# A change to a kernel

A Trainium2 kernel in raw Bass. Each change is traced through the code before it is run; then its result is given, and at the end why.

## The inputs

From the reference program:

~~~python
kernel_name = 'mk_early_fusion_d2_tok_img1024_r4_232fd7'
~~~

The reference program's inputs, by name, type and shape:

~~~text
x: float32 [16, 3, 96, 96]
txt: float32 [16, 128, 256]
L0_tok_cls_token: float32 [1, 1, 256]
L0_tok_cls_pos_embedding: float32 [1, 1, 256]
L0_tok_ln1_g: float32 [768]
L0_tok_ln1_b: float32 [768]
L0_tok_W: float32 [768, 256]
L0_tok_bias: float32 [256]
L0_tok_ln2_g: float32 [256]
L0_tok_ln2_b: float32 [256]
L0_attn_wq: float32 [256, 256]
L0_attn_wk_a: float32 [64, 256]
L0_attn_wk_b: float32 [256, 64]
L0_attn_wv_a: float32 [64, 256]
L0_attn_wv_b: float32 [256, 64]
L0_attn_wo: float32 [256, 256]
L0_ffn_w_red: float32 [256, 16]
L0_ffn_wg: float32 [8, 16]
L0_ffn_w1: float32 [8, 256, 1024]
L0_ffn_b1: float32 [8, 1024]
L0_ffn_w2: float32 [8, 1024, 256]
L0_ffn_b2: float32 [8, 256]
L1_attn_Wqk: float32 [256, 128]
L1_attn_bqk: float32 [128]
L1_attn_gamma: float32 [2, 128]
L1_attn_beta: float32 [2, 128]
L1_attn_Wv: float32 [256, 256]
L1_attn_bv: float32 [256]
L1_attn_rel_emb: float32 [32, 1]
L1_ffn_router_w: float32 [256, 8]
L1_ffn_router_b: float32 [8]
L1_ffn_w1: float32 [8, 256, 1024]
L1_ffn_b1: float32 [8, 1024]
L1_ffn_w2: float32 [8, 1024, 256]
L1_ffn_b2: float32 [8, 256]
~~~

## The kernel

This version passes the check below. Parts that the changes do not touch are left out, as marked.

~~~python
import math
from contextlib import ExitStack
import numpy as np
import concourse.bass as bass
from concourse import mybir
ALU = mybir.AluOpType
ACT = mybir.ActivationFunctionType
AX = mybir.AxisListType
F32 = mybir.dt.float32
F16 = mybir.dt.float16
BF16 = mybir.dt.bfloat16
I32 = mybir.dt.int32
EPS = 1e-5
B, D = 16, 256
PATCH, HP, NTXT = 768, 6, 128
NPATCH = HP * HP
SEQ = 1 + NPATCH + NTXT
TOK = B * SEQ
TP, NT = 120, 22
PT, NPT = 2 * NPATCH, B // 2
KP = PATCH // 128
HALF = NT // 2
DK = D // 128
NH, HD = 16, 16
LAT = 64
MAIN, REM = 128, SEQ - 128
PAIR = 2 * SEQ
REM_B = 64
NU = NH // 2
OW = HD + 1
E, F, GD = 8, 1024, 16
FK = F // 128
SLOT = 128
SLOT_TILES = (TOK + E * (SLOT - 1)) // SLOT
SLOTS = SLOT_TILES * SLOT
TOPK = 512
# ... lines 37 to 39 left out
def tokenise(nc, sem, m, d):
    with ExitStack() as ctx:
        def sb(name, shape, dt=F32):
            return ctx.enter_context(nc.sbuf_tensor(name, shape, dt))
# ... lines 44 to 46 left out
        xT = sb("patches_T", [128, 2, KP, PT])
        w = sb("tok_w", [128, KP, D])
        gb = sb("ln1_gb", [128, 2, KP])
        rows = sb("tok_rows", [PT, 3, D])
# ... lines 51 to 65 left out
        small_in, w_in = sem("tok_small_in"), sem("tok_w_in")
        eps_set, psum_zero = sem("tok_eps_set"), sem("psum_zeroed")
        st1_done, mv1_done, std1_done, rstd1_done = (sem(n) for n in ("st1", "mv1", "std1", "rstd1"))
        xn_ready, xp_ready, xg_ready, xT_ready, y_ready, tok_ready = (
# ... lines 70 to 73 left out
        ps = m.ps
# ... lines 75 to 77 left out
        with nc.Block() as block:
# ... lines 79 to 127 left out
            def _(pool):
# ... lines 129 to 141 left out
                off = gb[:, 1, :].unsqueeze(2).to_broadcast([128, KP, PT])
# ... lines 143 to 147 left out
            def _(act):
                act.wait_ge(eps_set, 1)
                act.wait_ge(mv1_done, NPT)
                act.activation(std[:], mv[:, :, 1], ACT.Sqrt, bias=eps[:, 0:1]).then_inc(std1_done, 1)
                act.wait_ge(mv2_done, NPT)
                act.activation(std2[:], mv2[:, :, 1], ACT.Sqrt, bias=eps[:, 0:1]).then_inc(std2_done, 1)
            @block.vector
            def _(dve):
# ... lines 156 to 200 left out
                with dve.Fori(0, NPT) as j:
                    row = tok[:, bass.ds(j, 1), :].rearrange("p a k -> p (a k)")
# ... lines 203 to 208 left out
def normalise(nc, sem, m, tag):
    with ExitStack() as ctx:
        def sb(name, shape, dt=F32):
            return ctx.enter_context(nc.sbuf_tensor(name + tag, shape, dt))
# ... lines 213 to 219 left out
        ps = m.ps
        with nc.Block() as block:
# ... lines 222 to 242 left out
            def _(pe):
                for t in range(NT):
                    pe.wait_ge(xn_ready, t + 1)
                    if t >= 4:
                        pe.wait_ge(xT_ready, t - 3)
                    for c in range(DK):
                        last = pe.transpose(ps[:, t % 4, c * TP:(c + 1) * TP], m.xn[:, t, c * 128:(c + 1) * 128],
                                            m.ident[0:TP, 0:TP])
                    last.then_inc(xp_ready, 1)
            @block.scalar
            def _(act):
                act.wait_ge(eps_set, 1)
                for g in range(2):
                    act.wait_ge(mv_done, (g + 1) * HALF)
                    act.activation(std[:, g * HALF:(g + 1) * HALF], mv[:, g * HALF:(g + 1) * HALF, 1], ACT.Sqrt,
                                   bias=eps[:, 0:1]).then_inc(std_done, 1)
                for t in range(NT):
                    act.wait_ge(xp_ready, t + 1)
                    act.copy(m.xT[:, :, t * TP:(t + 1) * TP],
                             ps[:, t % 4, 0:DK * TP].rearrange("p (c t) -> p c t", c=DK)).then_inc(xT_ready, 1)
def attend0(nc, sem, m, d):
    with ExitStack() as ctx:
        def sb(name, shape, dt=F32):
            return ctx.enter_context(nc.sbuf_tensor(name, shape, dt))
# ... lines 267 to 283 left out
        ps = m.ps
        S, T, O, QB, KB = 0, 2, 4, 6, 7
# ... lines 286 to 292 left out
        with nc.Block() as block:
            @block.tensor
            def _(pe):
# ... lines 296 to 319 left out
                def scores(t, n, u):
                    if u == 0:
                        pe.wait_ge(kd_ready, t + 1)
                        pe.wait_ge(qd_ready, t + 1)
                    pe.wait_ge(exps_done, t * NU + u + 1)
                    c, pr = u // 4, u % 4
                    pe.matmul(ps[:, S + u % 2, 0:2 * SEQ], q[:, n, c, 0:MAIN],
                              kd[:, n, c, 2 * pr:2 * pr + 2].rearrange("p h t -> p (h t)"), start=True, stop=True)
                    pe.matmul(ps[:, S + u % 2, 2 * SEQ:3 * SEQ], qd[:, n, c, pr].rearrange("p a t -> p (a t)"),
                              k[:, n, c, :], start=True, stop=True).then_inc(s_ready, 1)
# ... lines 330 to 335 left out
                def weigh_values(t, n, u):
                    bank, at = O + u // 4, (u % 4) * 4 * OW
# ... lines 338 to 389 left out
            def _(dve):
# ... lines 391 to 402 left out
                def keep_v(t, n):
# ... lines 404 to 406 left out
                    vb = v[:, n].rearrange("p u s (a w) -> p u s a w", a=4)
# ... lines 408 to 452 left out
            def _(pool):
                pool.memset(qd[:], 0.0).then_inc(qd_blank, 1)
                pool.wait_ge(qd_blank, 1)
                def split_heads(t, n):
                    mask = m.head_mask[:]
# ... lines 458 to 473 left out
            def _(act):
# ... lines 475 to 485 left out
                def out_back(t):
# ... lines 487 to 489 left out
                    for ab in range(2):
                        c0 = 256 + ab * (128 + REM_B)
                        last = act.copy(m.xT[:, ab, bass.ds(t * SEQ + MAIN, REM)], ps[:, KB, c0:c0 + REM])
                    last.then_inc(oT_done, 1)
                def step(t, n, first, last):
                    for u in range(NU):
                        act.wait_ge(max_ready, t * NU + u + 1)
                        for s in range(3):
                            x = act.activation(p[:, u % 2, :, s], ps[:, S + u % 2, s * SEQ:(s + 1) * SEQ], ACT.Exp,
                                               bias=nmax[:, u % 2, s:s + 1])
# ... lines 500 to 510 left out
def project0(nc, sem, m, d):
    y_ready, y_added = sem("wo_ready"), sem("wo_added")
    ps = m.ps
    with nc.Block() as block:
        @block.sync
        def _(sp):
            for e in range(E):
                sp.dma_start(m.w2[:, e], d["w2"][e].rearrange("(c p) n -> p c n", p=128)).then_inc(m.expert_in, 16)
        @block.tensor
        def _(pe):
            for t in range(NT):
                if t >= 2:
                    pe.wait_ge(y_added, t - 1)
                for c in range(DK):
                    last = pe.matmul(ps[0:TP, t % 2, 0:D], m.xT[:, c, t * TP:(t + 1) * TP], m.wo[:, c, :],
                                     start=(c == 0), stop=(c == DK - 1))
                last.then_inc(y_ready, 1)
        @block.vector
        def _(dve):
            with dve.Fori(0, NT // 2) as i:
                for n in range(2):
                    t = i * 2 + n
                    dve.wait_ge(y_ready, i * 2 + n + 1)
                    dve.tensor_tensor(m.h[:, bass.ds(t, 1), :], m.h[:, bass.ds(t, 1), :],
                                      ps[0:TP, n, 0:D].unsqueeze(1), ALU.add).then_inc(y_added, 1)
def build(nc, d, out, upto=99):
    with ExitStack() as ctx:
        def sb(name, shape, dt=F32):
            return ctx.enter_context(nc.sbuf_tensor(name, shape, dt))
# ... lines 540 to 542 left out
        def sem(name):
            handle = nc.alloc_semaphore(name)
            stage_sems.append(handle)
            return handle
        m = Mem()
        m.ps = ctx.enter_context(nc.psum_tensor("psum", [128, 8, 512], F32))
        m.h0 = nc.dram_tensor("h0", [TOK, D], F32).ap()
        m.xs = nc.dram_tensor("expert_rows", [SLOTS, D], F32).ap()
        m.ident = sb("ident", [128, 128])
        m.h = sb("h", [TP, NT, D])
        m.xT = sb("xT", [128, DK, TOK])
# ... lines 554 to 556 left out
        m.w1 = sb("w1", [128, E, DK, F])
        m.expert_loads = [(m.w1[:, e], d["w1"][e].rearrange("(c p) f -> p c f", p=128)) for e in range(E)]
        if True:
# ... lines 560 to 594 left out
            m.w2 = sb("w2", [128, E, FK, D])
            project0(nc, sem, m, d)
        m.ys = nc.dram_tensor("expert_outs", [SLOTS, D], F32).ap()
        m.relv = nc.dram_tensor("rel_values", [128, 512], F32).ap()
# ... lines 599 to 607 left out
                normalise(nc, sem, m, "_1")
                route0(nc, sem, esb, m, d)
            experts0(nc, sem, m, d)
            with nc.sbuf_tensor("expert_rows_back", [TP, NT, D], F32) as back:
                m.back = back
                combine0(nc, sem, m)
        nc.clear_and_free_semaphores(stage_sems)
        nc.all_engine_barrier()
        stage_sems.clear()
        with nc.sbuf_tensor("xn_2", [TP, NT, D], F32) as xn:
# ... lines 618 to 624 stand in the diff
        m.row1 = sb("row1", [128, E * 4], I32)
        with nc.sbuf_tensor("xn_3", [TP, NT, D], F32) as xn:
            m.xn = xn
            normalise(nc, sem, m, "_3")
            scores1(nc, sem, m, d, out)
        choose1(nc, sem, m, d)
        experts1(nc, sem, m, d, out)
def route0(nc, sem, sb, m, d):
    with ExitStack() as ctx:
        def tmp(name, shape, dt=F32):
# ... lines 635 to 649 left out
        before = tmp("before", [TP, TP])
# ... lines 651 to 673 left out
        ps = m.ps
        with nc.Block() as block:
            @block.sync
            def _(sp):
                loads = [(w_red[:], d["w_red"].rearrange("(c p) n -> p c n", p=128)), (wg[:], d["wg"]),
                         (iota8[:], d["iota8"].to_broadcast([TP, E])),
                         (rows128[:], d["rows128"].to_broadcast([TP, 21])),
                         (tiles_j[:], d["tiles_j"]), (keep[:], d["keep"].unsqueeze(0).to_broadcast([TP, E, NT])),
                         (before[:], d["before"]), (spread[:], d["spread16"]), (diag[:], d["diag_mask"])]
                for dst, src in loads:
                    sp.dma_start(dst, src).then_inc(tabs_in, 16)
            @block.tensor
            def _(pe):
                pe.wait_ge(tabs_in, 16 * 9)
                pe.wait_ge(wgn, 1)
                pe.transpose(ps[0:GD, 7, 0:E], wg2[:], m.ident[0:E, 0:E]).then_inc(wg_ps, 1)
# ... lines 690 to 713 left out
            def _(act):
                act.wait_ge(wgsum, 1)
                act.activation(wgs[:, 1:2], wgs[:, 0:1], ACT.Sqrt).then_inc(wgrt, 1)
                act.wait_ge(red_ps, 1)
                act.copy(red[:], ps[0:TP, 0, 0:NT * GD]).then_inc(red_sb, 1)
                act.wait_ge(red_ps, 2)
                act.copy(redT[:], ps[:, 1, 0:3 * TP].rearrange("p (g t) -> p g t", g=3)).then_inc(red_sb, 1)
                act.wait_ge(step, 2)
                act.activation(z[:], z[:], ACT.Exp).then_inc(exps, 1)
            @block.vector
            def _(dve):
                dve.memset(ones[:], 1.0)
                dve.wait_ge(tabs_in, 16 * 9)
                dve.tensor_tensor(wg2[:], wg[:], wg[:], ALU.mult).then_inc(wgsq, 1)
# ... lines 728 to 732 left out
                dve.reciprocal(wgs[:, 3:4], wgs[:, 2:3]).then_inc(wgrc, 1)
                dve.wait_ge(wgrc, 1)
                dve.tensor_scalar(wg2[:], wg[:], wgs[:, 3:4], None, ALU.mult).then_inc(wgn, 1)
# ... lines 736 to 738 left out
                dve.tensor_tensor(wgd[:], ps[:, 7, 64:64 + E].unsqueeze(1).to_broadcast([128, 8, E]), diag[:],
                                  ALU.mult).then_inc(wgd_sb, 1)
# ... lines 741 to 747 left out
                dve.tensor_tensor(eq[:], lps, over(mx[:]), ALU.is_equal).then_inc(step, 1)
                dve.wait_ge(step, 3)
                i8 = iota8[:].unsqueeze(1).to_broadcast([TP, NT, E])
                dve.tensor_tensor(eq[:], eq[:], i8, ALU.mult).then_inc(step, 1)
# ... lines 752 to 754 left out
                dve.tensor_tensor(oh[:], over(first[:]), i8, ALU.is_equal).then_inc(step, 1)
# ... lines 756 to 795 left out
            def _(pool):
                pool.wait_ge(slots_ready, 1)
                pool.wait_ge(m.zero_out, 16)
                for t in range(NT):
                    pool.indirect_dma_start(m.xs, bass.IndirectOffsetOnAxis(m.slot[:, t:t + 1], 0),
                                            m.xn[:, t, :], None).then_inc(scattered, 16)
                pool.wait_ge(scattered, 16 * NT)
def experts0(nc, sem, m, d):
    with ExitStack() as ctx:
# ... lines 805 to 810 left out
        xT = tmp("e0_xT", [128, 2, DK, SLOT])
# ... lines 812 to 815 left out
        xp_ready, xT_ready, u_ready, u_sb, up_ready, hT_ready, y_ready, y_sb = (
            sem("e0_" + n) for n in ("xp", "xT", "u", "u_sb", "up", "hT", "y", "y_sb"))
        ps = m.ps
        XB, UB, TB, YB = 0, 1, 3, 5
# ... lines 820 to 825 left out
        with nc.Block() as block:
            @block.sync
            def _(sp):
                sp.dma_start(b1T[:], d["b1T"]).then_inc(b_in, 16)
                sp.dma_start(b2[:], d["b2"].unsqueeze(0).to_broadcast([128, E, D])).then_inc(b_in, 16)
                for n in range(2):
                    sp.dma_start(x[:, n:n + 1, :], xs_t[:, n:n + 1, :]).then_inc(x_in[n], 16)
                with sp.Fori(0, SLOT_TILES // 2 - 1) as i:
                    for n in range(2):
                        sp.wait_ge(xp_ready, i * 2 + n + 1)
                        sp.dma_start(x[:, n:n + 1, :], xs_t[:, bass.ds(i * 2 + n + 2, 1), :]).then_inc(x_in[n], 16)
            @block.tensor
            def _(pe):
# ... lines 839 to 862 left out
                def down(j, n):
                    e = expert_of(pe, j)
                    pe.wait_ge(hT_ready, j * 2 + 2)
                    pe.wait_ge(y_sb, j + 1)
# ... lines 867 to 870 left out
                    last.then_inc(y_ready, 1)
# ... lines 872 to 888 left out
            def _(act):
                act.sem_inc(y_sb, 2)
# ... lines 891 to 903 left out
            def _(dve):
                dve.wait_ge(b_in, 32)
                def turned_x(n, count):
                    dve.wait_ge(xp_ready, count)
                    dve.tensor_copy(xT[:, n], ps[:, XB, 0:256].rearrange("p (c t) -> p c t", c=DK)).then_inc(xT_ready, 1)
# ... lines 909 to 912 left out
                def finish(j, n, stored):
                    e = expert_of(dve, j)
                    dve.wait_ge(y_ready, j + 1)
                    if stored is not None:
                        dve.wait_ge(y_out, stored)
                    dve.tensor_tensor(y[:, n:n + 1, :], ps[:, YB + n, 0:D].unsqueeze(1), b2[:, bass.ds(e, 1), :],
                                      ALU.add).then_inc(y_sb, 1)
# ... lines 920 to 938 left out
            def _(pool):
                with pool.Fori(0, SLOT_TILES // 2) as i:
                    for n in range(2):
                        pool.wait_ge(y_sb, i * 2 + n + 3)
                        pool.dma_start(ys_t[:, bass.ds(i * 2 + n, 1), :], y[:, n:n + 1, :]).then_inc(y_out, 16)
                pool.wait_ge(y_out, 16 * SLOT_TILES)
def combine0(nc, sem, m):
    gathered, added = sem("c0_gathered"), sem("c0_added")
    with nc.Block() as block:
        @block.gpsimd
        def _(pool):
            for t in range(NT):
                pool.indirect_dma_start(m.back[:, t, :], None, m.ys,
                                        bass.IndirectOffsetOnAxis(m.slot[:, t:t + 1], 0)).then_inc(gathered, 16)
        @block.vector
        def _(dve):
            dve.wait_ge(gathered, 16 * NT)
            with dve.Fori(0, NT) as t:
                row = m.h[:, bass.ds(t, 1), :].rearrange("p a k -> p (a k)")
                dve.scalar_tensor_tensor(row, m.back[:, bass.ds(t, 1), :].rearrange("p a k -> p (a k)"),
                                         m.gate[:, bass.ds(t, 1)], row, ALU.mult, ALU.add).then_inc(added, 1)
def attend1(nc, sem, m, d):
# ... lines 961 to 1000 stand in the diff
                loads = [(wqk[:], d["wqk"].rearrange("(c p) n -> p c n", p=128)),
                         (wv[:], d["wv"].rearrange("(c p) n -> p c n", p=128)), (cst[:], d["a1_cst"]),
                         (bv[:], d["bv"].to_broadcast([128, D])), (rel1[:], d["rel_emb"]),
                         (buckets[:], d["buckets"]), (mask[:], d["mask1"])]
                for dst, src in loads:
                    sp.dma_start(dst, src).then_inc(w_in, 16)
# ... lines 1007 to 1018 stand in the diff
            @block.tensor
# ... lines 1020 to 1149 stand in the diff
            return ctx.enter_context(nc.sbuf_tensor(name, shape, dt))
        rw = tmp("router_w", [128, DK, E])
        rb = tmp("router_b", [TP, E])
        mx = tmp("s1_max", [TP, NT])
        rsum = tmp("s1_rsum", [TP, NT])
        z = tmp("s1_z", [TP, NT, E])
        ld, lg_ps, step, exps = sem("s1_in"), sem("s1_lg"), sem("s1_step"), sem("s1_exps")
        rows_out = sem("s1_rows_out")
        ps = m.ps
        with nc.Block() as block:
            @block.sync
            def _(sp):
                sp.dma_start(rw[:], d["router_w"].rearrange("(c p) n -> p c n", p=128)).then_inc(ld, 16)
                sp.dma_start(rb[:], d["router_b"].to_broadcast([TP, E])).then_inc(ld, 16)
                sp.dma_start(m.xrows.rearrange("(t p) d -> p t d", p=TP), m.xn[:]).then_inc(rows_out, 16)
                sp.dma_start(out.rearrange("(t p) d -> p t d", p=TP), m.h[:]).then_inc(rows_out, 16)
                sp.wait_ge(rows_out, 32)
            @block.tensor
            def _(pe):
                pe.wait_ge(ld, 32)
                for t in range(NT):
                    for c in range(DK):
                        last = pe.matmul(ps[0:TP, 0, t * E:(t + 1) * E], m.xT[:, c, t * TP:(t + 1) * TP],
                                         rw[:, c, :], start=(c == 0), stop=(c == DK - 1))
                last.then_inc(lg_ps, 1)
            @block.scalar
            def _(act):
                act.wait_ge(step, 3)
                act.activation(z[:], z[:], ACT.Exp).then_inc(exps, 1)
            @block.vector
            def _(dve):
# ... lines 1181 to 1183 left out
                dve.tensor_tensor(z[:], ps[0:TP, 0, 0:NT * E].rearrange("p (t e) -> p t e", e=E),
                                  rb[:].unsqueeze(1).to_broadcast([TP, NT, E]), ALU.add).then_inc(step, 1)
# ... lines 1186 to 1192 left out
                dve.reciprocal(rsum[:], mx[:]).then_inc(step, 1)
                dve.wait_ge(step, 5)
                dve.tensor_tensor(m.score[:], z[:], over(rsum[:]), ALU.mult)
def choose1(nc, sem, m, d):
    with ExitStack() as ctx:
# ... lines 1198 to 1207 left out
        before = tmp("before_c1", [TP, TP])
# ... lines 1209 to 1231 left out
        ps = m.ps
# ... lines 1233 to 1239 left out
        with nc.Block() as block:
            @block.sync
            def _(sp):
                for dst, src in [(bits[:], d["bits"]), (before[:], d["before"]),
                                 (keep[:], d["keep"].unsqueeze(0).to_broadcast([TP, E, NT])),
                                 (tilerow[:], d["tile_row"]), (iota[:], d["iota128"].to_broadcast([TP, 128]))]:
                    sp.dma_start(dst, src).then_inc(ld, 16)
            @block.vector
            def _(dve):
# ... lines 1249 to 1253 left out
                with dve.Fori(0, NB) as i:
# ... lines 1255 to 1262 left out
                    dve.scalar_tensor_tensor(ok[:], ps[0:TP, 0, 0:E], float(TOPK),
                                             bits[:, bass.ds(i, 1)].to_broadcast([TP, E]),
                                             ALU.is_ge, ALU.mult).then_inc(c_ok, 1)
# ... lines 1266 to 1270 left out
                dve.tensor_tensor(eq[:], m.score[:], tf, ALU.is_equal).then_inc(step, 1)
# ... lines 1272 to 1274 left out
                dve.tensor_scalar(need[:], ps[0:TP, 1, 0:E], -1.0, float(TOPK), ALU.mult, ALU.add).then_inc(step, 1)
                def prefix(bank, at):
                    dve.tensor_copy(cs[:], by_tile(ps[0:TP, bank, 0:NE]).rearrange("p t e -> p e t")).then_inc(step, 1)
                    dve.wait_ge(step, at + 1)
                    dve.tensor_tensor_scan(incl[:].rearrange("p e t -> p (e t)"), keep[:].rearrange("p e t -> p (e t)"),
                                           cs[:].rearrange("p e t -> p (e t)"), 0.0, ALU.mult, ALU.add).then_inc(step, 1)
# ... lines 1281 to 1336 left out
            def _(pe):
# ... lines 1338 to 1349 left out
                pe.matmul(ps[:, 6, 0:E * 20], zeros[:, 0:128], zeros[:, 0:E * 20], start=True, stop=False,
                          skip_group_check=True)
# ... lines 1352 to 1360 left out
                pe.matmul(ps[:, 6, 0:E * 20], zeros[:, 0:128], zeros[:, 0:E * 20], start=False, stop=True,
                          skip_group_check=True).then_inc(found_ps, 1)
def experts1(nc, sem, m, d, out):
    with ExitStack() as ctx:
# ... lines 1365 to 1370 left out
        xT = tmp("e1_xT", [128, DK, TOPK])
# ... lines 1372 to 1375 left out
        xp_ready, xT_ready, h_ready, hT_ready, y_ready, ysum_ready, y_sb, added = (
            sem("e1_" + n) for n in ("xp", "xT", "h", "hT", "y", "ysum", "y_sb", "added"))
        ps = m.ps
        HB, XB, YB = 0, 4, 6
        w_in = m.ring_in
        with nc.Block() as block:
            @block.sync
            def _(sp):
                sp.dma_start(b1T[:], d["b1T_1"]).then_inc(b_in, 16)
                sp.dma_start(b2[:], d["b2_1"].unsqueeze(0).to_broadcast([128, E, D])).then_inc(b_in, 16)
                with sp.Fori(0, E // 2 - 1) as i:
                    for n in range(2):
                        sp.wait_ge(h_ready, i * 2 * FK + (n + 1) * FK)
                        sp.dma_start(m.w1[:, n:n + 1], d["w1_1"].rearrange("e (c p) f -> p e c f", p=128)
                                     [:, bass.ds(i * 2 + n + 2, 1)]).then_inc(w_in[n], 16)
                        sp.wait_ge(y_ready, i * 2 * NS + (n + 1) * NS)
                        sp.dma_start(m.w2[:, n:n + 1], d["w2_1"].rearrange("e (c p) f -> p e c f", p=128)
                                     [:, bass.ds(i * 2 + n + 2, 1)]).then_inc(w_in[n], 16)
            @block.gpsimd
            def _(pool):
# ... lines 1396 to 1402 left out
                for e in range(E):
                    if e >= 1:
                        pool.wait_ge(added, 16 * NS * e)
                    for s in range(NS):
                        pool.wait_ge(y_sb, e * NS + s + 1)
                        c = e * NS + s
                        pool.indirect_dma_start(out, bass.IndirectOffsetOnAxis(m.row1[:, c:c + 1], 0),
                                                y[:, e % 2, s, :], None, compute_op=ALU.add).then_inc(added, 16)
# ... lines 1411 to 1413 left out
                pool.wait_ge(added, 16 * NS * E)
            @block.tensor
            def _(pe):
                with pe.Fori(0, E // 2) as i:
                    for n in range(2):
# ... lines 1419 to 1425 left out
                        pe.wait_ge(w_in[n], i * 32 + 32)
# ... lines 1427 to 1434 left out
                        for s in range(NS):
# ... lines 1436 to 1439 left out
                            last.then_inc(y_ready, 1)
            @block.scalar
            def _(act):
                act.sem_inc(hT_ready, 4)
                act.wait_ge(b_in, 32)
                with act.Fori(0, E // 2) as i:
                    for n in range(2):
                        for f in range(FK):
                            act.wait_ge(h_ready, i * 2 * FK + n * FK + f + 1)
                            act.activation(hT[:, f, :], ps[:, HB + f % 4, :], ACT.Relu,
                                           bias=b1T[:, bass.ds(i * 2 + n, 1), f]).then_inc(hT_ready, 1)
            @block.vector
            def _(dve):
                dve.sem_inc(ysum_ready, 2)
                dve.wait_ge(b_in, 32)
                with dve.Fori(0, E // 2) as i:
                    for n in range(2):
                        for c in range(DK):
                            dve.wait_ge(xp_ready, i * 4 + n * 2 + c + 1)
                            dve.tensor_copy(xT[:, c, :], ps[:, XB + c, :]).then_inc(xT_ready, 1)
                        for s in range(NS):
                            k = n * NS + s
                            dve.wait_ge(y_ready, i * 2 * NS + k + 1)
                            dve.tensor_tensor(ysum[:, s % 2:s % 2 + 1], ps[:, YB + s % 2, 0:D].unsqueeze(1),
                                              b2[:, bass.ds(i * 2 + n, 1)], ALU.add).then_inc(ysum_ready, 1)
                            dve.wait_ge(ysum_ready, i * 2 * NS + k + 3)
                            dve.wait_ge(added, i * 32 * NS)
                            dve.tensor_scalar(y[:, n, s, :], ysum[:, s % 2, :],
                                              m.gate1[:, bass.ds((i * 2 + n) * NS + s, 1)], None, ALU.mult)\
                               .then_inc(y_sb, 1)
def layouts(inputs):
    f32 = np.float32
    g = {n: np.asarray(a) for n, a in inputs.items()}
    x = g["x"].reshape(B, 3, HP, 16, HP, 16).transpose(0, 2, 4, 3, 5, 1).reshape(B * NPATCH, PATCH)
    inv = (1.0 / 10000.0 ** (np.arange(0, HD, 2, dtype=f32) / f32(HD))).astype(f32)
    ang = np.repeat(np.arange(NH, dtype=f32)[:, None] * inv[None, :], 2, 1).reshape(-1)
    sign = np.where(np.arange(D) % 2, 1, -1)
    scale = np.array([[0.25], [1.0]], f32)
    cos, sin = (np.cos(ang) * scale).astype(f32), (np.sin(ang) * sign * scale).astype(f32)
    swap = np.arange(D) ^ 1
    rem_mask = np.zeros((128, 4), f32)
    rem_mask[0:3 * REM:3, 0] = 1
    rem_mask[1:3 * REM:3, 1] = 1
    rem_mask[2:3 * REM:3, 2:4] = 1
    head_mask = (np.arange(128)[:, None] // HD == np.arange(8)[None]).astype(f32)
    o_order = np.concatenate([(2 * u + ab) * HD + np.arange(HD) for ab in range(2) for u in range(NU)])
    yy, xx = np.meshgrid(np.arange(HP), np.arange(HP), indexing="ij")
    omega = (1.0 / 10000.0 ** (np.arange(D // 4, dtype=f32) / f32(D // 4 - 1))).astype(f32)
    yy, xx = yy.reshape(-1, 1).astype(f32) * omega, xx.reshape(-1, 1).astype(f32) * omega
    pos = np.concatenate([np.sin(xx), np.cos(xx), np.sin(yy), np.cos(yy)], 1).astype(f32)
    n = np.maximum(np.arange(512) - (SEQ - 1), 0)
    large = 16 + (np.log(np.maximum(n, 1).astype(f32) / 16) / math.log(128 / 16) * 16).astype(np.int32)
# ... lines 1492 to 1498 stand in the diff
        "patches": x, "txt": g["txt"], "ident": np.eye(128, dtype=f32),
        "ln1_gb": np.stack([gb(g["L0_tok_ln1_g"]), gb(g["L0_tok_ln1_b"])], 1),
        "tok_bias": g["L0_tok_bias"][None], "ln2_g": g["L0_tok_ln2_g"][None], "ln2_b": g["L0_tok_ln2_b"][None],
        "pos": np.concatenate([pos, pos], 0), "cls": g["L0_tok_cls_token"][0],
        "cls_pos": g["L0_tok_cls_pos_embedding"][0], "tok_w": g["L0_tok_W"],
        "wq": g["L0_attn_wq"].T, "wq_swap": g["L0_attn_wq"][swap].T,
        "wlat": np.concatenate([g["L0_attn_wk_a"].T, g["L0_attn_wv_a"].T], 1),
        "wkb": g["L0_attn_wk_b"].T, "wkb_swap": g["L0_attn_wk_b"][swap].T, "head_mask": head_mask,
        "wvb": g["L0_attn_wv_b"].T, "wo": g["L0_attn_wo"].T[o_order],
        "rot_cos": cos, "rot_sin": sin, "rem_mask": rem_mask,
        "w1": g["L0_ffn_w1"], "w2": g["L0_ffn_w2"], "w_red": g["L0_ffn_w_red"], "wg": g["L0_ffn_wg"],
        "b1T": g["L0_ffn_b1"].reshape(E, FK, 128).transpose(2, 0, 1).reshape(128, E * FK), "b2": g["L0_ffn_b2"],
        "iota8": (np.arange(E, dtype=f32) - E)[None], "rows128": (np.arange(21, dtype=f32) * 128)[None],
        "tiles_j": np.arange(SLOT_TILES, dtype=f32)[None],
        "keep": np.tile(np.arange(NT) > 0, (E, 1)).astype(f32),
        "spread16": np.tile(np.eye(GD, dtype=f32), (1, 8)),
        "diag_mask": np.repeat(np.eye(8, dtype=f32), GD, 0)[:, :, None] * np.ones((1, 1, E), f32),
        "before": np.triu(np.ones((TP, TP), f32), 1),
        "wqk": g["L1_attn_Wqk"], "wv": g["L1_attn_Wv"], "bv": g["L1_attn_bv"][None],
        "a1_cst": np.stack([g["L1_attn_bqk"], *g["L1_attn_gamma"], *g["L1_attn_beta"]], 1),
        "rel_emb": g["L1_attn_rel_emb"], "buckets": buckets, "mask1": mask1,
        "router_w": g["L1_ffn_router_w"], "router_b": g["L1_ffn_router_b"][None],
        "bits": np.tile((1 << np.arange(29, -1, -1)).astype(np.int32), (TP, 1)),
# ... lines 1522 to 1538 left out
~~~

## The check

Each version is built for the chip and then run in the instruction-level simulator with its race detector on. The run must end, and the outputs must be finite and agree with the reference within bounds. A version can fail by a data race, a semaphore race, a deadlock, NaN or inf, wrong values, a read of memory that it has not written, or a refusal by the build. The simulator fills memory that was never written with NaN and refuses most reads of bytes that still belong to an earlier tile. The race detector takes semaphore waits and drains, with what follows from them, as order. Queue order serves between TensorE's matmuls and transposes, except in the row-tile case below; on another engine it does not order a compute instruction's write after an earlier compute instruction's read, whatever the distance. It also counts as data races, when nothing orders them, two engines on one PSUM bank and 32-partition quadrant, reads included; two matmuls from different row tiles of one tiling mode into one bank and quadrant; and two Pool instructions in which different Q7 cores both read or both write the same 16 partitions, the cores being counted from each operand's start partition. A wait on an engine's compute instruction covers its earlier compute instructions. Most reads of SBUF or PSUM bytes last written under another tensor's name are refused, padding included.

## Change 1, to the kernel above

~~~diff
--- before.py
+++ after.py
@@ -618,7 +618,6 @@
             m.xn = xn
             normalise(nc, sem, m, "_2")
         attend1(nc, sem, m, d)
-        residual1(nc, sem, m)
         m.xrows = nc.dram_tensor("normed_rows", [TOK, D], F32).ap()
         m.score = sb("score", [TP, NT, E])
         m.gate1 = sb("gate1", [128, E * 4])
@@ -961,40 +960,42 @@
     with ExitStack() as ctx:
         def sb(name, shape, dt=F32):
             return ctx.enter_context(nc.sbuf_tensor(name, shape, dt))
+        PAIRS = B // 2
+        W = PAIR + REM
         wqk = sb("a1_wqk", [128, DK, 128])
         wv = sb("a1_wv", [128, DK, D])
         cst = sb("a1_cst", [128, 5])
         bv = sb("a1_bv", [128, D])
         rel1 = sb("a1_rel1", [32, 1])
         rel = sb("a1_rel", [32, 128])
-        rel_wide = sem("a1_rel_wide")
         buckets = sb("a1_buckets", [32, 512])
         relv = sb("a1_relv", [128, 512])
-        mask = sb("a1_mask", [128, SEQ + REM])
-        bias = sb("a1_bias", [128, SEQ + REM])
-        xp = sb("a1_x", [128, DK, PAIR])
-        pre = sb("a1_pre", [128, PAIR])
-        qk = sb("a1_qk", [128, PAIR])
-        q = sb("a1_q", [128, PAIR])
-        k = sb("a1_k", [128, PAIR])
-        vpre = sb("a1_vpre", [128, 2, 2, D])
-        v = sb("a1_v", [128, 2, 2, D])
-        y0 = sb("a1_y0", [128, 2, SEQ + REM])
-        y1 = sb("a1_y1", [128, 2, SEQ + REM])
-        gl = sb("a1_gelu", [128, 2, SEQ + REM])
-        at = sb("a1_attn", [128, 2, SEQ + REM])
-        w_in, rel_ps, rel_sb, rel_out, bias_in, bias_sc = (
-            sem("a1_" + n) for n in ("w_in", "rel_ps", "rel_sb", "rel_out", "bias_in", "bias_sc"))
-        x_ready, qk_ps, qk_sb, q_sb, k_sb = (sem("a1_" + n) for n in ("x", "qk_ps", "qk_sb", "q_sb", "k_sb"))
-        v_ps, vb, v_sb = sem("a1_v_ps"), sem("a1_vb"), sem("a1_v_sb")
-        s_ps, c0, c1, c2, c3, c4, gelu, attn = (sem("a1_" + n) for n in ("s_ps", "c0", "c1", "c2", "c3", "c4", "gelu", "attn"))
-        o_ps, o_sb = sem("a1_o_ps"), sem("a1_o_sb")
-        zero = sem("a1_zero")
+        mask = sb("a1_mask", [128, W])
+        bias = sb("a1_bias", [128, W])
+        xr = sb("a1_x_rem", [128, 2, DK, 2, 64])
+        qk = sb("a1_qk", [128, 2, PAIR])
+        y = sb("a1_y", [128, 2, W])
+        z = sb("a1_y_is_zero", [128, 2, W])
+        r = sb("a1_recip", [128, 2, W])
+        gl = sb("a1_gelu", [128, 2, W])
+        at = sb("a1_attn", [128, 2, W])
+        room1 = m.w1[:, 2:].rearrange("p e c f -> p (e c f)")
+        room2 = m.w2[:, 2:].rearrange("p e c f -> p (e c f)")
+        q, k = room1[:, 0:TOK], room1[:, TOK:2 * TOK]
+        v = room2[:, 0:PAIRS * 3 * D].rearrange("p (i s n) -> p i s n", i=PAIRS, s=3)
+        names = ("w_in zero rel_wide rel_ps rel_sb rel_out bias_in bias_sc x_rem qk_ps qk_sb q_sb k_sb v_ps v_sum v_sb "
+                 "s_ps y_raw y_zero y_sb recip masked gelu attn o_ps o_sb turned added").split()
+        (w_in, zero, rel_wide, rel_ps, rel_sb, rel_out, bias_in, bias_sc, x_rem, qk_ps, qk_sb, q_sb, k_sb, v_ps, v_sum,
+         v_sb, s_ps, y_raw, y_zero, y_sb, recip, masked, gelu, attn, o_ps, o_sb, turned, added) = (
+            sem("a1_" + n) for n in names)
         ps = m.ps
-        QB, VB, SB, OB = 0, 1, 3, 5
+        QB, VB = 0, 2
+        TB, OB, SB = 0, 2, 6
+        REL = 7
         STD = float(np.sqrt(0.25 * np.pi))
         MU = float(np.sqrt(0.5))
-        W = SEQ + REM
+        def tiles_of(p):
+            return range(p * PAIR // TP, (p + 1) * PAIR // TP)
         with nc.Block() as block:
             @block.sync
             def _(sp):
@@ -1007,12 +1008,12 @@
                 sp.wait_ge(rel_sb, 1)
                 sp.dma_start(m.relv, relv[:]).then_inc(rel_out, 16)
                 sp.wait_ge(rel_out, 16)
-                rv = m.relv
-                def strip(rows, cols, off):
-                    return bass.AP(rv.tensor, rv.offset + off, [[511, rows], [1, cols]])
-                sp.wait_ge(zero, 1)
-                sp.dma_start(bias[:, 0:SEQ], strip(128, SEQ, SEQ - 1)).then_inc(bias_in, 16)
-                sp.dma_start(bias[0:REM, SEQ:W], strip(REM, REM, SEQ - 1)).then_inc(bias_in, 16)
+                def strip(rows, cols):
+                    return bass.AP(m.relv.tensor, m.relv.offset + SEQ - 1, [[511, rows], [1, cols]])
+                sp.wait_ge(zero, 2)
+                for b in range(2):
+                    sp.dma_start(bias[:, b * SEQ:(b + 1) * SEQ], strip(128, SEQ)).then_inc(bias_in, 16)
+                    sp.dma_start(bias[64 * b:64 * b + REM, PAIR:W], strip(REM, REM)).then_inc(bias_in, 16)
                 for e in range(2):
                     sp.dma_start(m.w1[:, e], d["w1_1"][e].rearrange("(c p) f -> p c f", p=128)).then_inc(m.ring_in[e], 16)
                     sp.dma_start(m.w2[:, e], d["w2_1"][e].rearrange("(c p) n -> p c n", p=128)).then_inc(m.ring_in[e], 16)
@@ -1020,130 +1021,180 @@
             def _(pe):
                 pe.wait_ge(w_in, 16 * 7)
                 pe.wait_ge(rel_wide, 1)
-                pe.matmul(ps[:, QB, :], rel[:], buckets[:], start=True, stop=True).then_inc(rel_ps, 1)
-                pe.wait_ge(rel_sb, 1)
-                with pe.Fori(0, B // 2) as i:
-                    pe.wait_ge(qk_sb, i)
-                    cols = bass.ds(i * PAIR, PAIR)
+                pe.matmul(ps[:, REL, :], rel[:], buckets[:], start=True, stop=True).then_inc(rel_ps, 1)
+                for p in range(PAIRS):
+                    if p >= 2:
+                        pe.wait_ge(qk_sb, p - 1)
                     for c in range(DK):
-                        last = pe.matmul(ps[:, QB, 0:PAIR], wqk[:, c, :], m.xT[:, c, cols],
+                        last = pe.matmul(ps[:, QB + p % 2, 0:PAIR], wqk[:, c, :], m.xT[:, c, p * PAIR:(p + 1) * PAIR],
                                          start=(c == 0), stop=(c == DK - 1))
                     last.then_inc(qk_ps, 1)
-                    pe.wait_ge(x_ready, i + 1)
+                    if p >= 2:
+                        pe.wait_ge(v_sum, p - 1)
+                    bank = VB + 2 * (p % 2)
                     for b in range(2):
-                        pe.wait_ge(vb, i * 2)
-                        for h, (r0, rn) in enumerate(((0, MAIN), (MAIN, REM))):
-                            for c in range(DK):
-                                last = pe.matmul(ps[0:rn, VB + b, h * D:(h + 1) * D],
-                                                 xp[:, c, b * SEQ + r0:b * SEQ + r0 + rn], wv[:, c, :],
-                                                 start=(c == 0), stop=(c == DK - 1))
-                        last.then_inc(v_ps, 1)
-                    pe.wait_ge(q_sb, i + 1)
-                    pe.wait_ge(k_sb, i + 1)
+                        o = (2 * p + b) * SEQ
+                        for c in range(DK):
+                            pe.matmul(ps[:, bank, b * D:(b + 1) * D], m.xT[:, c, o:o + MAIN], wv[:, c, :],
+                                      start=(c == 0), stop=(c == DK - 1))
+                    pe.wait_ge(x_rem, p + 1)
+                    for c in range(DK):
+                        last = pe.matmul(ps[:, bank + 1, 0:D], xr[:, p % 2, c].rearrange("p b t -> p (b t)"), wv[:, c, :],
+                                         start=(c == 0), stop=(c == DK - 1))
+                    last.then_inc(v_ps, 1)
+                def scores(p):
+                    if p >= 2:
+                        pe.wait_ge(y_raw, p - 1)
                     for b in range(2):
-                        pe.wait_ge(c0, i * 2)
-                        o = b * SEQ
-                        pe.matmul(ps[:, SB + b, 0:SEQ], k[:, o:o + MAIN], q[:, o:o + SEQ], start=True, stop=True)
-                        pe.matmul(ps[0:REM, SB + b, SEQ:W], k[:, o + MAIN:o + SEQ], q[:, o + MAIN:o + SEQ],
-                                  start=True, stop=True).then_inc(s_ps, 1)
+                        o = (2 * p + b) * SEQ
+                        pe.matmul(ps[:, SB + p % 2, b * SEQ:(b + 1) * SEQ], k[:, o:o + MAIN], q[:, o:o + SEQ],
+                                  start=True, stop=True)
                     for b in range(2):
-                        pe.wait_ge(v_sb, i * 2 + b + 1)
-                        pe.wait_ge(attn, i * 2 + b + 1)
-                        pe.wait_ge(o_sb, i * 2)
+                        o = (2 * p + b) * SEQ
+                        last = pe.matmul(ps[64 * b:64 * b + REM, SB + p % 2, PAIR:W], k[:, o + MAIN:o + SEQ],
+                                         q[:, o + MAIN:o + SEQ], start=True, stop=True)
+                    last.then_inc(s_ps, 1)
+                def weigh_values(p):
+                    pe.wait_ge(attn, p + 1)
+                    if p >= 2:
+                        pe.wait_ge(o_sb, p - 1)
+                    for b in range(2):
+                        bank = OB + 2 * (p % 2) + b
+                        rows = slice(64 * b, 64 * b + REM)
                         for c in range(DK):
-                            pe.matmul(ps[:, OB + b, c * SEQ:(c + 1) * SEQ], v[:, b, 0, c * 128:(c + 1) * 128],
-                                      at[:, b, 0:SEQ], start=True, stop=False, skip_group_check=True)
-                            last = pe.matmul(ps[:, OB + b, c * SEQ + MAIN:(c + 1) * SEQ],
-                                             v[0:REM, b, 1, c * 128:(c + 1) * 128],
-                                             at[0:REM, b, SEQ:W], start=False, stop=True, skip_group_check=True)
-                        last.then_inc(o_ps, 1)
+                            pe.matmul(ps[:, bank, c * SEQ:(c + 1) * SEQ], v[:, p, b, c * 128:(c + 1) * 128],
+                                      at[:, p % 2, b * SEQ:(b + 1) * SEQ], start=True, stop=False, skip_group_check=True)
+                            last = pe.matmul(ps[:, bank, c * SEQ + MAIN:(c + 1) * SEQ], v[rows, p, 2, c * 128:(c + 1) * 128],
+                                             at[rows, p % 2, PAIR:W], start=False, stop=True, skip_group_check=True)
+                    last.then_inc(o_ps, 1)
+                def turn_back(p):
+                    pe.wait_ge(o_sb, p + 1)
+                    for t in tiles_of(p):
+                        if t >= 2:
+                            pe.wait_ge(added, t - 1)
+                        for c in range(DK):
+                            last = pe.transpose(ps[0:TP, TB + t % 2, c * 128:(c + 1) * 128],
+                                                m.xT[:, c, t * TP:(t + 1) * TP], m.ident[:])
+                        last.then_inc(turned, 1)
+                pe.wait_ge(q_sb, PAIRS)
+                pe.wait_ge(k_sb, PAIRS)
+                pe.wait_ge(v_sb, PAIRS)
+                scores(0)
+                for p in range(PAIRS):
+                    if p + 1 < PAIRS:
+                        scores(p + 1)
+                    if p >= 1:
+                        weigh_values(p - 1)
+                    if p >= 2:
+                        turn_back(p - 2)
+                weigh_values(PAIRS - 1)
+                turn_back(PAIRS - 2)
+                turn_back(PAIRS - 1)
             @block.gpsimd
             def _(pool):
+                pool.memset(xr[:], 0.0).then_inc(zero, 1)
                 pool.memset(bias[:], 0.0).then_inc(zero, 1)
                 pool.wait_ge(w_in, 16 * 7)
                 pool.tensor_copy(rel[:], rel1[:].to_broadcast([32, 128])).then_inc(rel_wide, 1)
-                with pool.Fori(0, B // 2) as i:
-                    pool.wait_ge(v_ps, i * 2)
-                    pool.tensor_copy(xp[:], m.xT[:, :, bass.ds(i * PAIR, PAIR)]).then_inc(x_ready, 1)
+                pool.wait_ge(zero, 2)
+                for p in range(PAIRS):
+                    if p >= 2:
+                        pool.wait_ge(v_ps, p - 1)
+                    pair = m.xT[:, :, p * PAIR:(p + 1) * PAIR].rearrange("p c (b t) -> p c b t", b=2)
+                    pool.tensor_copy(xr[:, p % 2, :, :, 0:REM], pair[:, :, :, MAIN:SEQ]).then_inc(x_rem, 1)
+                def find_zeros(p):
+                    pool.wait_ge(y_raw, p + 1)
+                    if p >= 2:
+                        pool.wait_ge(y_sb, p - 1)
+                    pool.tensor_scalar(z[:, p % 2], y[:, p % 2], 0.0, 1e-6, ALU.is_equal, ALU.mult).then_inc(y_zero, 1)
+                def apply_mask(p):
+                    pool.wait_ge(recip, p + 1)
+                    pool.tensor_tensor(r[:, p % 2], r[:, p % 2], mask[:], ALU.mult).then_inc(masked, 1)
+                find_zeros(0)
+                for p in range(PAIRS):
+                    if p + 1 < PAIRS:
+                        find_zeros(p + 1)
+                    apply_mask(p)
             @block.vector
             def _(dve):
-                dve.memset(ps[:, SB:SB + 2, :], 0.0)
+                dve.memset(ps[:, SB, :], 0.0)
                 dve.wait_ge(rel_ps, 1)
-                dve.tensor_scalar(relv[:], ps[:, QB, :], float(128 ** 0.5), None, ALU.mult).then_inc(rel_sb, 1)
-                dve.wait_ge(bias_in, 32)
+                dve.tensor_scalar(relv[:], ps[:, REL, :], float(128 ** 0.5), None, ALU.mult).then_inc(rel_sb, 1)
+                dve.wait_ge(w_in, 16 * 7)
+                for p in range(PAIRS):
+                    n, cols = p % 2, slice(p * PAIR, (p + 1) * PAIR)
+                    dve.wait_ge(qk_sb, p + 1)
+                    dve.tensor_scalar(q[:, cols], qk[:, n], cst[:, 1:2], cst[:, 3:4], ALU.mult, ALU.add).then_inc(q_sb, 1)
+                    dve.tensor_scalar(k[:, cols], qk[:, n], cst[:, 2:3], cst[:, 4:5], ALU.mult, ALU.add).then_inc(k_sb, 1)
+                    dve.wait_ge(v_ps, p + 1)
+                    bank = VB + 2 * n
+                    dve.tensor_tensor(v[:, p], ps[:, bank:bank + 2, :].rearrange("p k (b n) -> p (k b) n", b=2)[:, 0:3],
+                                      bv[:].unsqueeze(1).to_broadcast([128, 3, D]), ALU.add).then_inc(v_sum, 1)
+                dve.wait_ge(bias_in, 64)
                 dve.tensor_scalar(bias[:], bias[:], 1.0 / STD, -MU / STD, ALU.mult, ALU.add).then_inc(bias_sc, 1)
                 dve.wait_ge(bias_sc, 1)
-                dve.wait_ge(w_in, 16 * 7)
-                with dve.Fori(0, B // 2) as i:
-                    dve.wait_ge(qk_sb, i + 1)
-                    dve.tensor_scalar(q[:], qk[:], cst[:, 1:2], cst[:, 3:4], ALU.mult, ALU.add).then_inc(q_sb, 1)
-                    dve.tensor_scalar(k[:], qk[:], cst[:, 2:3], cst[:, 4:5], ALU.mult, ALU.add).then_inc(k_sb, 1)
-                    for b in range(2):
-                        dve.wait_ge(v_ps, i * 2 + b + 1)
-                        dve.wait_ge(v_sb, i * 2)
-                        dve.tensor_tensor(vpre[:, b], ps[:, VB + b, :].rearrange("p (h n) -> p h n", h=2),
-                                          bv[:].unsqueeze(1).to_broadcast([128, 2, D]), ALU.add).then_inc(vb, 1)
-                    for b in range(2):
-                        dve.wait_ge(s_ps, i * 2 + b + 1)
-                        dve.scalar_tensor_tensor(y0[:, b], ps[:, SB + b, 0:W], 1.0 / (SEQ * STD), bias[:],
-                                                 ALU.mult, ALU.add).then_inc(c0, 1)
-                    for b in range(2):
-                        dve.wait_ge(c0, i * 2 + b + 1)
-                        dve.tensor_scalar(y1[:, b], y0[:, b], 0.0, 1e-6, ALU.is_equal, ALU.mult).then_inc(c1, 1)
-                    for b in range(2):
-                        dve.wait_ge(c1, i * 2 + b + 1)
-                        dve.tensor_tensor(y0[:, b], y0[:, b], y1[:, b], ALU.add).then_inc(c2, 1)
-                    for b in range(2):
-                        dve.wait_ge(c2, i * 2 + b + 1)
-                        dve.reciprocal(y1[:, b], y0[:, b]).then_inc(c3, 1)
-                    for b in range(2):
-                        dve.wait_ge(c3, i * 2 + b + 1)
-                        dve.tensor_tensor(y1[:, b], y1[:, b], mask[:], ALU.mult).then_inc(c4, 1)
-                    for b in range(2):
-                        dve.wait_ge(c4, i * 2 + b + 1)
-                        dve.wait_ge(gelu, i * 2 + b + 1)
-                        dve.wait_ge(o_ps, i * 2)
-                        dve.tensor_tensor(at[:, b], gl[:, b], y1[:, b], ALU.mult).then_inc(attn, 1)
-                    for b in range(2):
-                        dve.wait_ge(o_ps, i * 2 + b + 1)
-                        dve.tensor_copy(m.xT[:, :, bass.ds(i * PAIR + b * SEQ, SEQ)],
-                                        ps[:, OB + b, 0:2 * SEQ].rearrange("p (c t) -> p c t", c=DK)).then_inc(o_sb, 1)
+                def argument(p):
+                    dve.wait_ge(s_ps, p + 1)
+                    if p >= 2:
+                        dve.wait_ge(gelu, p - 1)
+                        dve.wait_ge(recip, p - 1)
+                    dve.scalar_tensor_tensor(y[:, p % 2], ps[:, SB + p % 2, 0:W], 1.0 / (SEQ * STD), bias[:],
+                                             ALU.mult, ALU.add).then_inc(y_raw, 1)
+                def invert(p):
+                    dve.wait_ge(y_zero, p + 1)
+                    dve.tensor_tensor(y[:, p % 2], y[:, p % 2], z[:, p % 2], ALU.add).then_inc(y_sb, 1)
+                    dve.wait_ge(y_sb, p + 1)
+                    dve.reciprocal(r[:, p % 2], y[:, p % 2]).then_inc(recip, 1)
+                def attention(p):
+                    dve.wait_ge(masked, p + 1)
+                    dve.wait_ge(gelu, p + 1)
+                    if p >= 2:
+                        dve.wait_ge(o_ps, p - 1)
+                    dve.tensor_tensor(at[:, p % 2], gl[:, p % 2], r[:, p % 2], ALU.mult).then_inc(attn, 1)
+                def add_back(p):
+                    for t in tiles_of(p):
+                        dve.wait_ge(turned, t + 1)
+                        dve.tensor_tensor(m.h[:, t, :], m.h[:, t, :], ps[0:TP, TB + t % 2, 0:D], ALU.add).then_inc(added, 1)
+                argument(0)
+                for p in range(PAIRS):
+                    if p + 1 < PAIRS:
+                        argument(p + 1)
+                    invert(p)
+                    if p >= 1:
+                        attention(p - 1)
+                    if p >= 3:
+                        add_back(p - 3)
+                attention(PAIRS - 1)
+                for p in range(PAIRS - 3, PAIRS):
+                    add_back(p)
             @block.scalar
             def _(act):
                 act.wait_ge(w_in, 16 * 7)
-                with act.Fori(0, B // 2) as i:
-                    act.wait_ge(qk_ps, i + 1)
-                    act.wait_ge(q_sb, i)
-                    act.wait_ge(k_sb, i)
-                    act.activation(qk[:], ps[:, QB, 0:PAIR], ACT.Silu, bias=cst[:, 0:1]).then_inc(qk_sb, 1)
-                    for b in range(2):
-                        act.wait_ge(vb, i * 2 + b + 1)
-                        act.wait_ge(o_ps, i * 2)
-                        act.activation(v[:, b], vpre[:, b], ACT.Silu).then_inc(v_sb, 1)
-                    for b in range(2):
-                        act.wait_ge(c2, i * 2 + b + 1)
-                        act.wait_ge(attn, i * 2)
-                        act.activation(gl[:, b], y0[:, b], ACT.Gelu).then_inc(gelu, 1)
-def residual1(nc, sem, m):
-    y_ready, y_added = sem("r1_ready"), sem("r1_added")
-    ps = m.ps
-    with nc.Block() as block:
-        @block.tensor
-        def _(pe):
-            for t in range(NT):
-                if t >= 2:
-                    pe.wait_ge(y_added, t - 1)
-                for c in range(DK):
-                    last = pe.transpose(ps[0:TP, t % 2, c * 128:(c + 1) * 128], m.xT[:, c, t * TP:(t + 1) * TP],
-                                        m.ident[:])
-                last.then_inc(y_ready, 1)
-        @block.vector
-        def _(dve):
-            with dve.Fori(0, NT // 2) as i:
-                for n in range(2):
-                    dve.wait_ge(y_ready, i * 2 + n + 1)
-                    row = m.h[:, bass.ds(i * 2 + n, 1), :]
-                    dve.tensor_tensor(row, row, ps[0:TP, n, 0:D].unsqueeze(1), ALU.add).then_inc(y_added, 1)
+                for p in range(PAIRS):
+                    act.wait_ge(qk_ps, p + 1)
+                    if p >= 2:
+                        act.wait_ge(q_sb, p - 1)
+                        act.wait_ge(k_sb, p - 1)
+                    act.activation(qk[:, p % 2], ps[:, QB + p % 2, 0:PAIR], ACT.Silu, bias=cst[:, 0:1]).then_inc(qk_sb, 1)
+                    act.wait_ge(v_sum, p + 1)
+                    act.activation(v[:, p], v[:, p], ACT.Silu).then_inc(v_sb, 1)
+                def phi(p):
+                    act.wait_ge(y_sb, p + 1)
+                    if p >= 2:
+                        act.wait_ge(attn, p - 1)
+                    act.activation(gl[:, p % 2], y[:, p % 2], ACT.Gelu).then_inc(gelu, 1)
+                def keep_out(p):
+                    act.wait_ge(o_ps, p + 1)
+                    bank = OB + 2 * (p % 2)
+                    pair = m.xT[:, :, p * PAIR:(p + 1) * PAIR].rearrange("p c (b t) -> p b c t", b=2)
+                    act.copy(pair, ps[:, bank:bank + 2, 0:2 * SEQ].rearrange("p b (c t) -> p b c t", c=DK))\
+                       .then_inc(o_sb, 1)
+                for p in range(PAIRS):
+                    phi(p)
+                    if p >= 2:
+                        keep_out(p - 2)
+                keep_out(PAIRS - 2)
+                keep_out(PAIRS - 1)
 def scores1(nc, sem, m, d, out):
     with ExitStack() as ctx:
         def tmp(name, shape, dt=F32):
@@ -1492,7 +1543,8 @@
     bucket = np.where(n < 16, n, np.minimum(large, 31))
     buckets = (np.arange(32)[:, None] == bucket[None, :]).astype(f32)
     j, i = np.arange(128)[:, None], np.arange(SEQ)[None, :]
-    mask1 = np.concatenate([j <= i, (j[:, :1] <= i[:, :REM]) & (j < REM)], 1).astype(f32)
+    main, rem = j <= i, (j[:, :1] % 64 <= i[:, :REM]) & (j % 64 < REM)
+    mask1 = np.concatenate([main, main, rem], 1).astype(f32)
     def gb(a):
         return a.reshape(KP, 128).T
     d = {
~~~

### Trace

1. The diff, hunk by hunk.
 - `build`: drops the `residual1` call.
 - `attend1` buffers: `mask` and `bias` widen to W = 330 + 37 = 367. `xr`, `qk`, `y`, `z`, `r`, `gl` and `at` hold two slots. `q`, `k` and `v` move into `m.w1[:, 2:]` and `m.w2[:, 2:]`. There are 29 semaphores. Banks are QB 0-1, VB 2-5, TB 0-1, OB 2-5, SB 6-7 and REL 7.
 - sync: waits `zero` 2, then four bias DMAs.
 - tensor: static QK/V loop, then pipelined `scores`, `weigh_values`, `turn_back`.
 - gpsimd: remainder copies, `find_zeros`, `apply_mask`.
 - vector: q/k/v loop, then `argument`, `invert`, `attention`, `add_back`.
 - scalar: Silus, `phi`, `keep_out`. `residual1` is deleted.
 - `layouts`: new `mask1`.

2. Sizes. `m.w1[:, 2:]` has 6*2*1024 = 12288 floats and q plus k take 5280. `m.w2[:, 2:]` has 12288 and v takes 8*3*256 = 6144. The ring DMAs write only experts 0 and 1, so they are disjoint from these. Own buffers come to 734 + 512 + 660 + 3670 = 5576 floats, against 404 + 660 + 1320 + 2048 + 1616 = 6048 for their counterparts before, so space shrinks.

3. Bias and mask. The mask columns are 165 + 165 + 37 = 367, matching the tile. The bias DMAs raise `bias_in` by 64 and DVE waits 64. The lowest strip index within a row is 164 - 127 = 37 and the highest is 328, both inside 512. Both pool memsets precede `sp.wait_ge(zero, 2)`. Closed.

4. Does `argument` read unwritten PSUM in remainder rows 37-63 and 101-127? Bank 6 gets `dve.memset(ps[:, SB, :], 0.0)`. Bank 7 was filled by the REL matmul over all 128 partitions and 512 columns, and those values are finite. `apply_mask` multiplies the reciprocals there by 0. The value matmul takes only rows 64b to 64b+36 of the remainder. Nothing unwritten is consumed.

5. QK/V phase. For p = 2, PE waits `qk_sb` 1 and `v_sum` 1 before reusing banks 0, 2 and 3. ACT waits `q_sb` and `k_sb` 1 before reusing the `qk` slot. `xr` is reused by pool after `v_ps` 1. The view `[:, 0:3]` picks main b=0, main b=1 and the remainders, with the remainder of b at partitions 64b. PE then waits 8 on `q_sb`, `k_sb` and `v_sb`. This phase has no circular wait.

6. Could different row tiles meet in one bank? The 37-row matmuls start at row 0 for b=0 and row 64 for b=1, but `bank = OB + 2 * (p % 2) + b` keeps them apart. The second c's start clears the has_written bits of its bank, as the Trainium skill's PSUM page states, but leaves the data, and c=0 is already complete. Closed.

7. Slots in the second phase. Does `invert(p)` overwrite `r` while `attention(p-2)` may still read it? Queue order does not serve on DVE, but `dve.wait_ge(y_sb, p + 1)` waits on a later DVE instruction and so covers that read. `y` is guarded by `gelu` and `recip` p-1, `z` by `y_sb` p-1, `gl` by `attn` p-1 and `at` by `o_ps` p-1. These guards hold.

8. `tiles_of`, computed: p=0 gives 330//120 = 2, so tiles 0, 1. For p=1, 660//120 = 5, so tiles 2, 3, 4. For p=2, 990//120 = 8, so tiles 5, 6, 7. The last, p=7, is range(19, 22). Each tile ends within finished columns: tile 4 ends at 600, below 660. Coverage is complete, but a pair may have three tiles over two TB banks.

9. Do those three tiles fit the interleaving? In `turn_back`, `if t >= 2: pe.wait_ge(added, t - 1)`. PE order after `scores(0)`:
 - trip 0: scores(1).
 - trip 1: scores(2), weigh(0).
 - trip 2: scores(3), weigh(1), turn_back(0) with tiles 0 and 1, no `added` wait.
 - trip 3: scores(4), weigh(2), turn_back(1) with tiles 2, 3, 4, waiting `added` 1, 2, 3.
 - trip 4: scores(5), weigh(3), turn_back(2).

10. DVE order over the same stretch:
 - trip 3: argument(4), invert(3), attention(2), add_back(0), which raises `added` to 2.
 - trip 4: argument(5), invert(4), attention(3), add_back(1), whose first add raises `added` to 3.
 argument(4) needs `s_ps` 5, given by scores(4) at the head of PE trip 3, so DVE trip 3 can proceed. Its attention(2) needs `o_ps` 1, already given, and add_back(0) needs `turned` 2, given in PE trip 2. So `added` reaches 2, which lets tiles 2 and 3 through.

11. Tile 4 waits `added` 3. The only increment in `added` is in `add_back`, and the third one belongs to tile 2 in add_back(1). Ahead of it on DVE stands argument(5), with `dve.wait_ge(s_ps, p + 1)`, that is `s_ps` 6. `s_ps` rises once per `scores` call, so value 6 needs scores(5), which PE reaches only in trip 4, after turn_back(1). PE is held inside turn_back(1) at tile 4. PE waits for DVE and DVE for PE.

12. Can another engine break the ring? Pool's `find_zeros(5)` waits `y_raw` 6, which argument(5) must give. ACT can run `keep_out(2)` and `phi(4)`, but neither increments `added` or `s_ps`. No other increment of either semaphore exists, and timing plays no part.

13. Weighing. Slots, banks and masks trace clean up to this point, so no race or bad read is found ahead. The cycle between `added` 3 and `s_ps` 6 is certain on every schedule. The forecast is a hang in `attend1`, at the transposition of tile 4.

Verdict before the run: it deadlocks (chance of passing: 3 in 100).

### Result

The version deadlocked.

~~~text
DeadlockException: Deadlock detected!
simulate(): machine quiescent with 25 timeline(s) still parked — deadlock:
  Core 0: DVE waits for PE, PE waits for DVE.
  The program has branches, so an instruction said to be still to come may never run.
  Core 0: DVE is stuck at I-4424 (EventSemaphore, just before kernel.py:1141): a1_s_ps (Sem128) is 5 and must be >= 6. PE I-4150 (Matmult, kernel.py:1054) would add 1, but comes 5 instructions after I-4144, where PE is stuck; 2 more instructions would add to it.
  Core 0: PE is stuck at I-4144 (Matmult, kernel.py:1076): a1_added (Sem139) is 2 and must be >= 3. DVE I-4435 (TensorTensor, kernel.py:1157) would add 1, but comes 6 instructions after I-4424, where DVE is stuck; 19 more instructions would add to it.
  Core 0: ACT is stuck at I-4572 (EventSemaphore, just before kernel.py:1185): a1_y_sb (Sem131) is 4 and must be >= 
~~~

## Trying a fix

Step 11 found this ring: DVE is stuck with a1_s_ps at 5 of 6, PE with a1_added at 2 of 3. A repair must give `added` 3 before `argument(5)`, so `add_back` has to trail by two pairs, as `turn_back` does; its tail shortens likewise.

~~~diff
--- before.py
+++ after.py
@@ -1163,8 +1163,8 @@
                     if p >= 1:
                         attention(p - 1)
-                    if p >= 3:
-                        add_back(p - 3)
+                    if p >= 2:
+                        add_back(p - 2)
                 attention(PAIRS - 1)
-                for p in range(PAIRS - 3, PAIRS):
+                for p in range(PAIRS - 2, PAIRS):
                     add_back(p)
             @block.scalar
~~~

DVE trip p now ends in add_back(p-2), after the attention(p-1) that PE's weigh_values(p-1) needs, and after the invert(p) that lets ACT reach keep_out(p-2). Each turn_back then meets its adds in the same trip. The tail adds pairs 6 and 7, so all 22 tiles stay covered. Buffers and counts are unchanged. The remaining risk is a race or wrong value that the hang hid. Chance of passing: 88 in 100.

The patched version passed the check.

The run confirms that no deadlock or hidden fault remains for the check; the patched version was not run on a chip. The patch cures the fault. It gives up one pair of slack: `add_back(p)` stood behind `argument(p + 4)`, and now stands only behind `argument(p + 3)`. "A repair must give `added` 3 before `argument(5)`" and "has to trail by two pairs" are false: delaying `turn_back` by one pair, with its tail, would put `scores(5)` ahead of `turn_back(1)`.

## Why change 1 failed

The rule comes from the code. Only two TB banks are used, so the third tile of one `turn_back` needs an add of that same pair, and that add must not stand behind a DVE wait for later PE work. The removed `residual1` ran in its own block, with no `scores` interleaved.

The waits are in the program and hold on every schedule, so a chip would hang too (not run).

The trace in hindsight. The forecast was right, by the real cause. Steps 8 to 11 decided it, and the message confirmed them.

Step 1 is false: "There are 29 semaphores". The names string and the tuple each hold 28.

Step 12 is false: "ACT can run `keep_out(2)` and `phi(4)`". `phi(4)` waits `y_sb` 5, which `invert(4)` gives after the stuck `argument(5)`, and `keep_out(2)` stands behind `phi(4)`. The step's conclusion survives, since ACT increments neither `added` nor `s_ps`.

The patched version leaves the buffers, banks and masks of steps 2 to 7 unchanged, and its pass settles them for the check.

To carry over. When a separate stage is merged into a software pipeline, count the largest group one call handles against its buffer slots. If the group is larger, check that the consumer frees a slot for that same group before it waits on any later work of the producer.
